# Transformer block: masked attention with spatial distance bias, then an MLP

A Trainium2 kernel in raw Bass, and a series of changes to it. Each change is traced through the code, then its result is given.

`build_block` runs one transformer block over 16 batches, with five engine programs that walk the same slot numbers from `FIRST_SLOT` to `LAST_SLOT`. The sync queue issues loads, transposing copies and stores; TensorE multiplies fp16 high and low parts in three passes; ScalarE, VectorE and GpSimd split, normalise and evacuate. Semaphores alone order the engines, and `Gate` emits a wait only when its value exceeds the largest one already awaited for that semaphore on that queue. Many steady buffers are rings in an SBUF arena, while buffers such as `row_q`, `row_kv`, `rows_1`, `sq` and the mask tiles are placed with an explicit `off` over other tensors. Those shared bytes are safe only where one owner's last use is ordered before the next owner's write.

## The inputs

The reference program's inputs, by name, type and shape:

~~~text
x: float32 [16, 256, 512]
ctx_1024: float32 [16, 256, 512]
fside_BxSx2_0: float32 [16, 256, 2]
fside_BxS2x2_0: float32 [16, 256, 2]
mask_BxS2_bf1: bool [16, 256]
L0_xattn_q_norm_g: float32 [512]
L0_xattn_q_norm_b: float32 [512]
L0_xattn_kv_norm_g: float32 [512]
L0_xattn_kv_norm_b: float32 [512]
L0_xattn_in_proj_w: float32 [1536, 512]
L0_xattn_in_proj_b: float32 [1536]
L0_xattn_out_proj_w: float32 [512, 512]
L0_xattn_out_proj_b: float32 [512]
L0_xattn_spatial_scale: float32 [16]
L0_xattn_spatial_offset: float32 [16]
L0_xattn_mlp_norm_g: float32 [512]
L0_xattn_mlp_norm_b: float32 [512]
L0_xattn_mlp_w1: float32 [2048, 512]
L0_xattn_mlp_b1: float32 [2048]
L0_xattn_mlp_w2: float32 [512, 2048]
L0_xattn_mlp_b2: float32 [512]
~~~

## The kernel

This version passes the check below. Parts that the changes do not touch are left out, as marked.

~~~python
import itertools
from contextlib import ExitStack
import concourse.bass as bass
from concourse import mybir
F32 = mybir.dt.float32
F16 = mybir.dt.float16
U8 = mybir.dt.uint8
ALU = mybir.AluOpType
ACT = mybir.ActivationFunctionType
AX = mybir.AxisListType
P = 128
LN_EPS = 1e-05
TINY = 1e-20
HI, LO = 0, 1
PASSES = ((HI, HI), (HI, LO), (LO, HI))
W_SCALE = 2.0 ** 10
W_SCALE_WIDE = 2.0 ** 14
A_SCALE = 2.0 ** 10
H_SCALE = 2.0 ** 10
P_SCALE = 2.0 ** 14
class Gate:
    def __init__(self, engine):
        self.engine, self.reached = engine, {}
    def wait_ge(self, sem, value):
        if value > self.reached.get(id(sem), 0):
            self.reached[id(sem)] = value
            self.engine.wait_ge(sem, value)
def due(slot, first, every, count):
    k, rest = divmod(slot - first, every)
    return (k,) if rest == 0 and 0 <= k < count else ()
def build_block(nc, x, ctx, tok_xy, q_xy, mask, w_qkv, w_o, w_1, w_2, cols, b_o, b_2, sp_scale, sp_offset, out, w2_dram):
    B, L, D = x.shape
    T = ctx.shape[1]
    H = sp_scale.shape[1]
    HD = D // H
    FF = w_1.shape[1]
    KT = D // P
    LC, TC = L // P, T // P
    HG, HPG = H // 4, 4
    MT = FF // P
    N_ITEMS = B * H
    N_HG = B * HG
    N_TILES = B * LC
    SCORE_SCALE = float(HD) ** -0.5
    assert (B, L, T, D, HD, KT, HG, MT) == (16, 256, 256, 512, 32, 4, 4, 16)
    es = ExitStack()
    with es:
        ARENA, ARENA_END = 16512, 229344
        at, top = {}, [ARENA]
        def sb(name, shape, dt, off=None):
            size = mybir.dt.size(dt)
            for n in shape[1:]:
                size *= n
            if off is None:
                off = top[0]
                top[0] += (size + 31) // 32 * 32
                assert top[0] <= ARENA_END, (name, top[0])
            at[name] = off
            return nc.alloc_sbuf_tensor_at(name, shape, dt, offset=off)
        SOFT_RING, NAT_RING, PT_RING, STACK_RING, DIST_RING, X1_RING, U_RING, HID_RING, W2_RING = 6, 4, 6, 2, 2, 6, 2, 2, 3
        CH, XT_RING, C_STAGES = 4, 3, 3
# ... lines 62 to 99 left out
        raw = sb("raw", [P, 4, D], F32)
        x1_n = sb("x1_n", [P, D], F32)
        x_nat = sb("x_nat", [P, 2, 2, D], F16)
        xT = sb("xT", [P, XT_RING, 2, 2 * KT, P], F16)
# ... lines 104 to 111 left out
        attnT = sb("attnT", [P, 2, 2, HG, L], F16)
        x1 = sb("x1", [P, X1_RING, D], F32)
        h_nat = sb("h_nat", [P, 2, 2, D], F16)
        hT = sb("hT", [P, 2, 2, 2 * KT, P], F16)
        u = sb("u", [P, U_RING, CH, L], F32)
        hid = sb("hid", [P, HID_RING, CH, 2, L], F16)
        w_stage = [sb(f"w_stage{i}", [P, KT, D], F32, at["w_1"] + i * KT * D * 4) for i in range(4)]
        c_stage = [sb(f"c_stage{i}", [P, KT, D], F32, off) for i, off in enumerate((at["u"], at["hid"], at["hT"]))]
        square_out = sb("square_out", [P, KT * D], F32, at["x1"])
        mask_f32 = sb("mask_f32", [B, T], F32, at["x1"] + (KT + 1) * D * 4 + 4 * T)
        sq = sb("sq", [P, LC, T], F32, at["x1_n"])
        row_kv = sb("row_kv", [1, D], F32, at["x1"] + KT * D * 4)
        row_q = sb("row_q", [1, D], F32, at["x1_n"])
        rows_1 = sb("rows_1", [P, D], F32, at["x1"] + (KT + 1) * D * 4)
        bias_v = sb("bias_v", [P, KT, P], F32, at["x1"] + KT * D * 4)
        mask_u8 = sb("mask_u8", [B, T], U8, at["x1"] + (KT + 1) * D * 4)
        cols_sq = sb("cols_sq", [P, cols.shape[1]], F32, at["x1"] + (KT + 1) * D * 4 + T)
        mask_row = sb("mask_row", [B, T], F16, at["x1"] + (KT + 1) * D * 4 + 2 * T)
        def bank(name):
            return es.enter_context(nc.psum_tensor(name, [P, 512], F32))
        ps_s = bank("ps_s")
        ps_pv = bank("ps_pv")
        ps_qk = bank("ps_qk")
        ps_vo = bank("ps_vo")
        ps_up = [bank("ps_up0"), bank("ps_up1")]
        ps_down = [bank("ps_down0"), bank("ps_down1")]
        def sem(name):
            return es.enter_context(nc.semaphore(name))
        def sems(name, count):
            return [sem(f"{name}{i}") for i in range(count)]
        DMA = 16
        G_Q, B_Q, G_KV, B_KV, B_IN, G_M, B_M, B_1 = 0, 4, 8, 12, 16, 28, 32, 36
        SEC_Q, SEC_K, SEC_V, SEC_O = range(4)
        ITEM, GROUP, BATCH = 1, HPG, H
        W1, W2 = range(2)
        N_CHUNKS = MT // CH
        FIRST = 32
        def by_scalar(i):
            return i < FIRST and i % 2 == 1
        def n_phi(i):
            return i + 1 - min(i + 1, FIRST) // 2
        UP = 31
        DOWN = UP + 6
        N_STEPS = B * MT
        FIRST_SLOT, LAST_SLOT = -32, DOWN + N_STEPS + 4
# ... lines 157 to 176 left out
        s_mkept, s_tv, s_brow, s_bcol, s_brow_o, s_bo_all = sem("s_mkept"), sem("s_tv"), sem("s_brow"), sem("s_bcol"), sem("s_brow_o"), sem("s_bo_all")
        s_row, s_rowd, s_rowd_1 = sem("s_row"), sems("s_rowd", 3), sem("s_rowd_1")
        ID_ONES, ID_HALF, ID_FILL, ID_STACK = 1, 3, 4, 5
        AT = {SEC_K: 0, SEC_Q: 1, SEC_V: 2, SEC_O: 3}
        N_W, AT_W1, AT_W2 = 12, 4, 8
        WSQ = (KT, 2 * KT, 2 * KT + 1, 2 * KT + 2)
        BIAS_K, BIAS_Q, BIAS_V, BIAS_1 = 2, 4, 5, 6
        GS = list(itertools.accumulate((2, 4, 1, 2) + (1, 1, 1, 2) + (1, 1, 1, 1)))
        GS_ALL = GS[-1] + 2
        GAINED_Q = GS[0] + 2
        TOTAL = (-30, -28, -4, 0) + tuple(range(0, 32, 4))
        NORM = (-28, -25, -3, 0) + tuple(range(1, 33, 4))
        GAIN = (-27, -24, -3, 1) + tuple(range(2, 34, 4))
        ROW_K, ROW_Q, ROW_V, ROW_1 = 1, 2, 3, 4
        def n_piece(n, k):
            return 4 + KT * n + k + 1
        def n_hi(w, k):
            return KT * w + k + 1
        def n_tile(b, n):
            return 4 * b + n + 1
        def n_half(b, tt):
            return 2 * b + tt + 1
        def n_pair(b, which):
            return 2 * b + which + 1
        def n_qk(G, which):
            return 2 * G + which + 1
        def n_stack(G):
            return 5 * DMA * (G // STACK_RING + 1)
        def n_pt(i):
            return DMA * (i // PT_RING + 1)
        QK_PROJ = -7
        V_PROJ, O_PROJ, H_APPLY = (0, 4), (23, 25), (25, 27)
# ... lines 209 to 224 left out
        MIX = {0: 0, 1: 1, 2: 0, 4: 2, 5: 2, 6: 2, 7: 2}
        def of_tensor(w):
            return slice(13 + w, 14 + w)
        fill = attnT[:, 0, HI, 0:2, :]
        mask_kept = stack[97:97 + B, 0, 0, 0, :]
        def pair(which):
            return slice(2 * which, 2 * which + 2)
        def at_tile(slot, steady, *early):
            for b, slots in enumerate(early):
                yield from ((b, n) for n in range(4) if slot == slots[n])
            for n in range(4):
                for b in due(slot, steady[n] + BATCH * len(early), BATCH, B - len(early)):
                    yield b + len(early), n
        def at_pair(slot, steady, *early):
            for b, slots in enumerate(early):
                yield from ((b, which) for which in range(2) if slot == slots[which])
            for which in range(2):
                for b in due(slot, steady[which] + BATCH * len(early), BATCH, B - len(early)):
                    yield b + len(early), which
# ... lines 244 to 248 left out
        def xT_of(b, which):
            return xT[:, (2 * b + which) % XT_RING, :, :, :]
# ... lines 251 to 254 left out
        def qk_bias(G, which):
            sec = SEC_Q if which else SEC_K
            return bias_qkv[:, sec * KT + G % HG:sec * KT + G % HG + 1]
# ... lines 258 to 265 left out
        def staged(n, k):
            return c_stage[n % C_STAGES][:, k, :]
        def n_staged(n):
            return DMA * (n // C_STAGES + 1)
        def w2_stage(s):
            return w_2_sb[:, s % W2_RING, :, :].bitcast(F32).rearrange("p w n -> p (w n)")
        def sync_program(engine):
# ... lines 273 to 279 left out
            def stack_copies(G):
                b, ring = G // HG, G % STACK_RING
                gate.wait_ge(s_qklo, n_qk(G, 1))
                gate.wait_ge(s_score, 4 * (G - STACK_RING) + 4)
                gate.wait_ge(s_mkept, DMA)
                gate.wait_ge(s_id, ID_STACK)
                for j in range(HPG):
                    src = qk_parts[32 * j:32 * j + 32, :, :, :].rearrange("p r w l -> p r (w l)")
                    dst = stack[0:96, ring, j, :, :].rearrange("p w l -> p (w l)")
                    e.dma_start(dst, src).then_inc(s_stack[ring], DMA)
                src = mask_kept[b:b + 1, :].rearrange("p (o t) -> p o t", o=1).to_broadcast([1, HPG, T])
                e.dma_start(stack[96:97, ring, :, 1, :], src).then_inc(s_stack[ring], DMA)
# ... lines 292 to 297 left out
            def bias_turn(sec):
                gate.wait_ge(s_row, AT[sec] + 1)
                e.dma_start(bias_qkv[:, sec * KT:(sec + 1) * KT], (row_q if sec == SEC_Q else row_kv)[:]).then_inc(s_rowd[sec], DMA)
            def bias_turn_1():
                gate.wait_ge(s_row, ROW_1)
                for c in range(N_CHUNKS):
                    e.dma_start(bias_1[:, c * CH:(c + 1) * CH], rows_1[32 * c:32 * c + 1, :]).then_inc(s_rowd_1, DMA)
            def keep_mask():
                gate.wait_ge(s_mrow, 2)
                e.dma_start(mask_kept, mask_row[:]).then_inc(s_mkept, DMA)
# ... lines 308 to 315 left out
            def h_turn(b, tt):
                gate.wait_ge(s_hlo, n_half(b, tt))
                gate.wait_ge(s_m1, MT * (b - 1))
                gate.wait_ge(s_wlo, n_piece(2 * N_CHUNKS - 3, KT - 1))
                e.dma_start_transpose(hT[:, b % 2, tt, :, :], h_nat[:, tt, :, :].rearrange("p w d -> p (w d)")).then_inc(s_ht[tt], DMA)
            def load_residual(t):
                ring = t % X1_RING
# ... lines 323 to 326 left out
                gate.wait_ge(s_store[ring], DMA * (t // X1_RING))
                e.dma_start(x1[:, ring, :], x_rows[t]).then_inc(s_res[ring], DMA)
            def load_w2(s):
                ring = s % W2_RING
# ... lines 331 to 333 left out
            def store_out(t):
                gate.wait_ge(s_out, t + 1)
                e.dma_start(out_rows[t], x1[:, t % X1_RING, :]).then_inc(s_store[t % X1_RING], DMA)
            def load_weight(sec):
                e.dma_start(w_stage[sec][:], w_src(sec)).then_inc(s_w[sec - SEC_V], DMA)
            def load_quarters(sec):
                for k in range(KT):
                    e.dma_start(w_stage[sec][:, k, :], w_src(sec)[:, k, :]).then_inc((s_wk if sec == SEC_K else s_wq)[k], DMA)
            def load_chunk(n, k):
                if n >= C_STAGES:
# ... lines 344 to 353 left out
            def load_mask():
                e.dma_start(mask_u8[:], mask).then_inc(s_mask, DMA)
            def load_out_bias():
                e.dma_start(b_o_sb[:], b_o.to_broadcast([P, D])).then_inc(s_bo, DMA)
            def load_mlp_bias():
                e.dma_start(b_2_sb[:], b_2.to_broadcast([P, D])).then_inc(s_b2, DMA)
            for slot in range(FIRST_SLOT, LAST_SLOT + 1):
                if slot == -32:
                    e.dma_start(cols_sb[:], cols).then_inc(s_cols, DMA)
                for sec, at_slot in ((SEC_K, -31), (SEC_Q, -29)):
                    if slot == at_slot:
                        load_quarters(sec)
                for sec, at_slot in ((SEC_V, -25), (SEC_O, -14)):
                    if slot == at_slot:
                        load_weight(sec)
                if slot == -28:
                    load_small()
                    load_mask()
                    load_coordinates(0)
                if slot == 0:
                    load_out_bias()
                if slot == 6:
                    load_mlp_bias()
                for sec, at_slot in ((SEC_K, -25), (SEC_Q, -24), (SEC_V, -1)):
                    if slot == at_slot:
                        bias_turn(sec)
                if slot == 18:
                    bias_turn_1()
                if slot == -4:
                    keep_mask()
                for G in due(slot, QK_PROJ + 4, GROUP, N_HG):
                    stack_copies(G)
                for i in due(slot, 4, ITEM, N_ITEMS):
                    p_turn(i)
                for b, n in at_tile(slot, (-18, -17, -9, -8), (-27, -26, -20, -19), (5, 6, 8, 9), (14, 15, 23, 24)):
                    x_turn(b, n)
                for tt in range(LC):
                    for b in due(slot, H_APPLY[tt] + 2, BATCH, B):
                        h_turn(b, tt)
                for s in due(slot, 20, ITEM, MT):
                    store_w2(s)
                for s in due(slot, DOWN - 2, ITEM, N_STEPS):
                    load_w2(s)
                for b, n in at_tile(slot, (-33, -32, -21, -20), (-32, -32, -30, -30), (-2, -1, 2, 3), (6, 7, 11, 12)):
                    load_tile(b, n)
                for b in after_first(slot, -4, 1):
# ... lines 400 to 410 left out
        def tensor_program(engine):
            e, gate = engine, Gate(engine)
            def weight_bias(sec):
                gate.wait_ge(s_cols, DMA)
                b_ln = B_Q if sec == SEC_Q else B_KV
                if sec == SEC_V:
                    gate.wait_ge(s_row, ROW_K)
                for k in range(KT):
                    if sec == SEC_V:
                        gate.wait_ge(s_w[0], DMA)
                    else:
                        gate.wait_ge((s_wk if sec == SEC_K else s_wq)[k], DMA)
                    mm = e.matmul(ps_bias[sec][0:1, :], cols_sb[:, b_ln + k:b_ln + k + 1], w_stage[sec][:, k, :],
                                  start=(k == 0), stop=(k == KT - 1))
                mm.then_inc(s_brow)
# ... lines 426 to 437 left out
            def column_totals():
                gate.wait_ge(s_colsum, 1)
                gate.wait_ge(s_id, ID_ONES)
                e.matmul(ps_tot[:, 0:13], one[:].to_broadcast([P, P]), sums[:, 0:13], start=True, stop=True).then_inc(s_tot)
            def total(w):
                gate.wait_ge(s_mix, 4)
                gate.wait_ge(s_n2, w)
                factors = (mix[:, MIX[w]:MIX[w] + 1] if w in MIX else one[:]).to_broadcast([P, P])
                if w in (AT[SEC_V], AT[SEC_O]):
                    gate.wait_ge(s_wsq, WSQ[w])
                    squares = sums[:, of_tensor(w)]
# ... lines 449 to 458 left out
            def qk_project():
                for G in range(N_HG):
                    b, hg = divmod(G, HG)
                    for which, sec in ((0, SEC_K), (1, SEC_Q)):
                        for tt in range(LC):
                            gate.wait_ge(s_xt[2 * which + tt], DMA * (b + 1))
                        gate.wait_ge(s_qklo, n_qk(G, which) - 1)
                        gate.wait_ge(s_wlo, AT[sec] + 1)
                        for k in range(KT):
                            for wp, xp in PASSES:
                                last = (k, wp, xp) == (KT - 1,) + PASSES[-1]
                                mm = e.matmul(ps_qk[:, which * L:(which + 1) * L], w_sec[sec][:, wp, k, hg * P:(hg + 1) * P],
                                              xT_of(b, which)[:, :, xp * KT + k, :], start=(k, wp, xp) == (0, 0, 0), stop=last)
                                if last:
                                    mm.then_inc(s_qk)
                                yield
            def vo_project():
                for use in vo_uses:
                    kind, b, tt = use
                    if kind == "v":
                        gate.wait_ge(s_xt[tt], DMA * (b + 1))
                        gate.wait_ge(s_wlo, AT[SEC_V] + 1)
                    else:
                        gate.wait_ge(s_alo, 4 * b + 4)
                        gate.wait_ge(s_wlo, AT[SEC_O] + 1)
                    gate.wait_ge(*vo_empty(use))
                    for k in range(KT):
                        for xp, wp in PASSES:
                            first, last = (k, xp, wp) == (0, 0, 0), (k, xp, wp) == (KT - 1,) + PASSES[-1]
                            if kind == "v":
                                mm = e.matmul(ps_vo[:], xT_of(b, 0)[:, tt, xp * KT + k, :],
                                              w_sec[SEC_V][:, wp, k, :], start=first, stop=last)
                            else:
                                mm = e.matmul(ps_vo[:], attnT[:, b % 2, xp, k, tt * P:(tt + 1) * P],
                                              w_sec[SEC_O][:, wp, k, :], start=first, stop=last)
                            if last:
                                mm.then_inc(s_v if kind == "v" else s_o)
                            yield
            def scores(i):
                ring, j = (i // 4) % STACK_RING, i % 4
                gate.wait_ge(s_stack[ring], n_stack(i // 4))
                gate.wait_ge(s_max, 2 * (i - 1) + 2)
                for lc in range(LC):
                    mm = e.matmul(ps_s[:, lc * T:(lc + 1) * T], stack[0:97, ring, j, 0, lc * P:(lc + 1) * P],
                                  stack[0:97, ring, j, 1, :], start=True, stop=True)
                mm.then_inc(s_score)
# ... lines 505 to 545 left out
            def clear_rows():
                e.matmul(ps_bias_1[:], w_sec[SEC_K][:, HI, 0, 0:P], w_sec[SEC_K][:, HI, 0, :], start=True, stop=True)
            def warm(count):
                gate.wait_ge(s_id, ID_FILL)
                for _ in range(count):
                    e.matmul(ps_pv[:], fill[:, 0, 0:P], fill, start=True, stop=True)
            def keep_busy(bank, count):
                if bank is ps_down[0]:
                    gate.wait_ge(s_bo_all, 1)
                gate.wait_ge(s_wlo, AT[SEC_K] + 1)
                for _ in range(count):
                    e.matmul(bank[:], w_sec[SEC_K][:, HI, 0, 0:P], w_sec[SEC_K][:, HI, 0, :], start=True, stop=True)
            STEPS = KT * len(PASSES)
            SLOT_STEPS = 14
            VO_FILL = 6
            qk, vo, vo_ready = qk_project(), vo_project(), 0
            for slot in range(FIRST_SLOT, LAST_SLOT + 1):
                for at_slot, count in ((-32, 10), (-30, 1), (-28, 1), (-8, 12), (-6, 6)):
                    if slot == at_slot:
                        warm(count)
                if slot == -32:
                    column_totals()
                if -1 <= slot < UP:
                    scores(slot + 1)
                for sec, at_slot in ((SEC_K, -31), (SEC_Q, -29), (SEC_V, -3)):
                    if slot == at_slot:
                        weight_bias(sec)
                if slot == 0:
                    clear_rows()
                if slot == 4:
                    value_bias_out()
                for s in due(slot, UP, ITEM, N_STEPS):
                    mlp_up(s)
                for which in range(2):
                    for G in due(slot, QK_PROJ + 2 * which, GROUP, N_HG):
                        for _ in range(STEPS):
                            next(qk)
# ... lines 583 to 605 left out
        def scalar_program(engine):
# ... lines 607 to 610 left out
            def quarter_squares(sec):
                for k in range(KT):
                    gate.wait_ge((s_wk if sec == SEC_K else s_wq)[k], DMA)
                    gate.wait_ge(s_wsq, KT * AT[sec] - KT + k + 1)
                    e.activation(square_out[:, k * D:(k + 1) * D], w_stage[sec][:, k, :], ACT.Square,
                                 accum_out=w_ssq[:, AT[sec], k:k + 1]).then_inc(s_wsq)
            def weight_square(sec):
                w = AT[sec]
                gate.wait_ge(s_w[sec - SEC_V], DMA)
                gate.wait_ge(s_wsq, WSQ[w - 1])
                e.activation(square_out[:], w_stage[sec][:].rearrange("p k n -> p (k n)"), ACT.Square,
# ... lines 622 to 624 left out
                gate.wait_ge(s_row, ROW_Q)
                gate.wait_ge(s_wh, KT * n + k)
                e.activation(ps_down[1][:], staged(n, k), ACT.Square, accum_out=ssq[:, KT * n + k:KT * n + k + 1]).then_inc(s_wh)
            def by_column(row):
                return row.rearrange("p (q m) -> p m q", m=KT)
            def bias_row(sec):
                gate.wait_ge(s_brow, AT[sec] + 1)
                if sec == SEC_V:
                    gate.wait_ge(s_rowd[SEC_K], DMA)
                e.activation(by_column((row_q if sec == SEC_Q else row_kv)[:]), ps_bias[sec][0:1, :].rearrange("p (m q) -> p m q", m=KT), ACT.Copy).then_inc(s_row)
            def bias_rows_1():
                gate.wait_ge(s_brow, 3 + N_CHUNKS)
                gate.wait_ge(s_mkept, DMA)
                gate.wait_ge(s_colsum, 1)
                e.activation(by_column(rows_1[0:97, :]), ps_bias_1[0:97, :].rearrange("p (m q) -> p m q", m=KT), ACT.Copy).then_inc(s_row)
            def weight_hi(sec, pieces):
                gate.wait_ge(s_gs, GAINED_Q if sec == SEC_Q else GS[AT[sec]])
                for k in pieces:
                    scale = factor[:, 2:3] if sec == SEC_O else gain[:, sec, k:k + 1]
                    e.activation(w_sec[sec][:, HI, k, :], w_stage[sec][:, k, :], ACT.Copy, scale=scale).then_inc(s_whi)
            def w1_hi(c, k):
                gate.wait_ge(s_gs, GS[AT_W1 + c])
                gate.wait_ge(s_wlo, 2)
                gate.wait_ge(s_brow, 2)
                e.activation(w_1_sb[:, HI, k, c * D:(c + 1) * D], staged(c, k), ACT.Copy, scale=gain_1[:, c, k:k + 1]).then_inc(s_whi)
# ... lines 650 to 654 left out
            def v_hi(b, tt):
                gate.wait_ge(s_v, n_half(b, tt))
                gate.wait_ge(s_pv, 4 * (b - 2) + 4)
                e.activation(v_parts[:, b % 2, tt, HI, :], ps_vo[:], ACT.Copy).then_inc(s_vhi)
# ... lines 659 to 678 left out
                e.activation(p_nat[:, nat, HI, :, :], soft[:, ring, :, :], ACT.Copy).then_inc(s_phi_odd)
            def attn_hi(G):
                b, hg = divmod(G, HG)
                gate.wait_ge(s_pv, G + 1)
                gate.wait_ge(s_o, n_half(b - 2, 1))
                e.activation(attnT[:, b % 2, HI, hg, :], ps_pv[:, 0:L], ACT.Copy, scale=1.0 / P_SCALE).then_inc(s_ahi)
            def dist_square(b, c):
                gate.wait_ge(s_xy, DMA * (b + 1))
                gate.wait_ge(s_cst, 1)
                gate.wait_ge(s_bias, H * (b - DIST_RING + 1))
                gate.wait_ge(s_d2, b)
                gate.wait_ge(s_hlo, 2 * (b - 2))
                gate.wait_ge(s_rowd[SEC_Q], DMA)
                for lc in range(LC):
                    dst = (dist[:, b % DIST_RING, lc, :], sq[:, lc, :])[c]
                    col = (b * LC + lc) * 2 + c
                    e.activation(dst, tok_rows[:, c, :], ACT.Square, bias=q_neg[:, col:col + 1]).then_inc(s_sq)
            def dist_sqrt(b):
                gate.wait_ge(s_d2, b + 1)
                d = dist[:, b % DIST_RING, :, :]
                e.activation(d, d, ACT.Sqrt).then_inc(s_dist)
            def up_out(s):
                chunk, i = divmod(s, CH)
                gate.wait_ge(s_m1, s + 1)
                gate.wait_ge(s_hidlo, chunk - U_RING + 1)
# ... lines 704 to 712 left out
            for slot in range(FIRST_SLOT, LAST_SLOT + 1):
# ... lines 714 to 722 left out
                    if by_scalar(i):
                        p_hi_odd(i)
                for i in due(slot, 0, ITEM, N_ITEMS):
                    exps(i)
                for G in due(slot, 10, GROUP, N_HG):
                    if slot < UP:
                        attn_hi(G)
                for s in due(slot, UP, ITEM, N_STEPS):
                    up_out(s)
                for tt in range(TC):
                    for b in due(slot, V_PROJ[tt] + 2, BATCH, B):
                        v_hi(b, tt)
                for sec, at_slot in ((SEC_K, -26), (SEC_Q, -24), (SEC_V, -2)):
                    if slot == at_slot:
                        bias_row(sec)
                if slot == 17:
                    bias_rows_1()
                for sec, at_slot in ((SEC_K, -25), (SEC_Q, -20), (SEC_V, -3)):
                    if slot == at_slot:
                        weight_hi(sec, range(KT))
                for half_of in due(slot, 1, ITEM, 2):
                    weight_hi(SEC_O, range(2 * half_of, 2 * half_of + 2))
                for sec, at_slot in ((SEC_K, -31), (SEC_Q, -30)):
                    if slot == at_slot:
                        quarter_squares(sec)
                for sec, at_slot in ((SEC_V, -6), (SEC_O, -2)):
                    if slot == at_slot:
                        weight_square(sec)
                for c in range(2):
# ... lines 752 to 767 left out
        def vector_program(engine):
# ... lines 769 to 778 left out
            def square_norm(w):
                gate.wait_ge(s_tot, w + 2)
                mine, square = norm2[:, w:w + 1], ps_tot[:, of_tensor(w)]
                if w in MIX:
                    bias = {AT[s]: s for s in (SEC_K, SEC_Q, SEC_V)}.get(w, 5 + w - AT_W1)
                    gate.wait_ge(s_mix, 4)
                    e.tensor_scalar(mine, square, bias_d[:, bias:bias + 1], TINY, ALU.add, ALU.max).then_inc(s_n2)
                else:
                    e.tensor_scalar(mine, square, TINY, None, ALU.max).then_inc(s_n2)
            def gains(w):
# ... lines 789 to 792 left out
                if w < AT[SEC_O]:
                    sec = {AT[s]: s for s in (SEC_K, SEC_Q, SEC_V)}[w]
                    g = G_Q if sec == SEC_Q else G_KV
                    e.tensor_scalar(gain[:, sec, :], cols_sb[:, g:g + KT], my_inv, W_SCALE, ALU.mult, ALU.mult).then_inc(s_gs)
                    if sec != SEC_V:
                        e.tensor_scalar(b_scale[:, sec:sec + 1], my_inv, A_SCALE, None, ALU.mult).then_inc(s_gs)
                elif w == AT[SEC_O]:
                    e.tensor_scalar(factor[:, 2:3], my_inv, W_SCALE_WIDE, None, ALU.mult).then_inc(s_gs)
                    e.scalar_tensor_tensor(out=factor[:, 3:4], in0=mine, scalar=1.0 / (A_SCALE * W_SCALE_WIDE),
                                           in1=norm[:, AT[SEC_V]:AT[SEC_V] + 1], op0=ALU.mult, op1=ALU.mult).then_inc(s_gs)
                elif w < AT_W2:
                    c = w - AT_W1
# ... lines 805 to 810 left out
            def score_factors():
                key, query = slice(AT[SEC_K], AT[SEC_K] + 1), slice(AT[SEC_Q], AT[SEC_Q] + 1)
                e.scalar_tensor_tensor(out=factor[:, 0:1], in0=norm[:, query], scalar=-SCORE_SCALE / A_SCALE ** 2,
                                       in1=norm[:, key], op0=ALU.mult, op1=ALU.mult).then_inc(s_gs)
                e.scalar_tensor_tensor(out=factor[:, 1:2], in0=inv[:, query], scalar=A_SCALE ** 2 / SCORE_SCALE,
                                       in1=inv[:, key], op0=ALU.mult, op1=ALU.mult).then_inc(s_gs)
# ... lines 817 to 824 left out
            def hidden_scales():
                gate.wait_ge(s_pow, N_W + 1)
                e.reciprocal(inv[:, N_W:N_W + 1], norm[:, N_W:N_W + 1]).then_inc(s_invw)
                gate.wait_ge(s_invw, N_W + 1)
                e.tensor_scalar(hid_scale[:], norm[:, AT_W2:N_W], inv[:, N_W:N_W + 1], A_SCALE, ALU.mult, ALU.mult).then_inc(s_gs)
                e.tensor_scalar(factor[:, 4:5], norm[:, N_W:N_W + 1], 1.0 / (A_SCALE * W_SCALE_WIDE), None, ALU.mult).then_inc(s_gs)
            def small_negate():
                gate.wait_ge(s_small, 3 * DMA)
                e.tensor_scalar(q_neg[:], q_neg[:], -1.0, None, ALU.mult).then_inc(s_cst)
            def small_scale():
                gate.wait_ge(s_gs, GS[AT[SEC_Q]])
                e.tensor_scalar(scale_neg[:], scale_neg[:], factor[:, 1:2], -1.0, ALU.mult, ALU.mult).then_inc(s_cst)
                e.tensor_scalar(offset_sb[:], offset_sb[:], factor[:, 1:2], None, ALU.mult).then_inc(s_cst)
            def bias_column(sec):
                part = slice(sec * KT, (sec + 1) * KT)
                gate.wait_ge(s_rowd[sec], DMA)
                e.tensor_tensor(bias_qkv[:, part], bias_qkv[:, part], cols_sb[:, B_IN + sec * KT:B_IN + (sec + 1) * KT], ALU.add).then_inc(s_bcol)
                gate.wait_ge(s_bcol, 2 * AT[sec] + 1)
                gate.wait_ge(s_gs, GAINED_Q if sec == SEC_Q else GS[AT[sec]])
                e.tensor_scalar(bias_qkv[:, part], bias_qkv[:, part], b_scale[:, sec:sec + 1], None, ALU.mult).then_inc(s_bcol)
            def bias_v_spread():
                gate.wait_ge(s_rowd[SEC_V], DMA)
                gate.wait_ge(s_wsq, WSQ[3])
                part = slice(SEC_V * KT, (SEC_V + 1) * KT)
                e.tensor_tensor(bias_qkv[:, part], bias_qkv[:, part], cols_sb[:, B_IN + SEC_V * KT:B_IN + (SEC_V + 1) * KT],
                                ALU.add).then_inc(s_tv)
                gate.wait_ge(s_tv, 1)
                e.tensor_copy(bias_v[:], bias_qkv[:, part].rearrange("p (k o) -> p k o", o=1).to_broadcast([P, KT, P])).then_inc(s_bcol)
# ... lines 853 to 859 left out
            def weight_lo(sec, pieces):
                for k in pieces:
                    gate.wait_ge(s_whi, n_hi(AT[sec], k))
                    scale = factor[:, 2:3] if sec == SEC_O else gain[:, sec, k:k + 1]
                    sub = e.scalar_tensor_tensor(out=w_sec[sec][:, LO, k, :], in0=w_stage[sec][:, k, :], scalar=scale,
                                                 in1=w_sec[sec][:, HI, k, :], op0=ALU.mult, op1=ALU.subtract)
                    if k == KT - 1:
                        sub.then_inc(s_wlo)
# ... lines 868 to 874 left out
            def w2_lo(s):
                c, m = divmod(s, CH)
                gate.wait_ge(s_whi, n_hi(AT_W2, s))
                e.scalar_tensor_tensor(out=w_2_sb[:, s % W2_RING, LO, :], in0=staged(N_CHUNKS + c, m), scalar=w_2_scale[:, c:c + 1],
                                       in1=w_2_sb[:, s % W2_RING, HI, :], op0=ALU.mult, op1=ALU.subtract).then_inc(s_wlo)
            def masks():
                gate.wait_ge(s_mask, DMA)
                e.tensor_scalar(mask_f32[:], mask_u8[:], 0.0, -3.0e38, ALU.is_equal, ALU.mult).then_inc(s_mrow)
                gate.wait_ge(s_mrow, 1)
                e.tensor_scalar(mask_row[:], mask_f32[:], 3.0e38, None, ALU.mult).then_inc(s_mrow)
# ... lines 885 to 896 left out
            def x_lo(b, n):
                gate.wait_ge(s_xhi, n_tile(b, n))
                e.tensor_tensor(x_nat[:, n % 2, LO, :], raw[:, n, :], x_nat[:, n % 2, HI, :], ALU.subtract).then_inc(s_xlo)
            def h_lo(b, tt):
                gate.wait_ge(s_hhi, n_half(b, tt))
                e.tensor_tensor(h_nat[:, tt, LO, :], x1_n[:], h_nat[:, tt, HI, :], ALU.subtract).then_inc(s_hlo)
            def v_lo(b, tt):
                hi, lo = [v_parts[:, b % 2, tt, part, :] for part in (HI, LO)]
# ... lines 905 to 910 left out
            def score_max(i):
# ... lines 912 to 914 left out
                gate.wait_ge(s_exp, 2 * (i - SOFT_RING) + 2)
                gate.wait_ge(s_gs, GS[AT[SEC_Q]])
                for lc in range(LC):
                    e.tensor_tensor_reduce(soft[:, ring, lc, :], ps_s[:, lc * T:(lc + 1) * T], soft[:, ring, lc, :], factor[:, 0:1],
# ... lines 919 to 943 left out
            def add_residual(b, tt):
                t = 2 * b + tt
                tile = x1[:, t % X1_RING, :]
                gate.wait_ge(s_o, t + 1)
                gate.wait_ge(s_xbo, t + 1)
                gate.wait_ge(s_gs, GS[AT[SEC_O]])
                e.scalar_tensor_tensor(out=tile, in0=ps_vo[:], scalar=factor[:, 3:4], in1=tile, op0=ALU.mult, op1=ALU.add).then_inc(s_x1)
            def h_stats(b, tt):
                t = 2 * b + tt
                gate.wait_ge(s_x1, t + 1)
                gate.wait_ge(s_hag, t - 1)
                e.bn_stats(stats[:, 4 + tt, :], x1[:, t % X1_RING, :]).then_inc(s_hst)
                gate.wait_ge(s_hst, t + 1)
                gate.wait_ge(s_hap, t - 1)
# ... lines 958 to 965 left out
            def mlp_out(t):
                tile = x1[:, t % X1_RING, :]
                gate.wait_ge(s_m2, MT * (t // 2 + 1))
                gate.wait_ge(s_xb2, t + 1)
                e.scalar_tensor_tensor(out=tile, in0=ps_down[t % 2][:], scalar=factor[:, 4:5], in1=tile, op0=ALU.mult, op1=ALU.add).then_inc(s_out)
            for slot in range(FIRST_SLOT, LAST_SLOT + 1):
# ... lines 972 to 975 left out
                for k in due(slot, 2, 2, N_ITEMS // 2):
                    inverse(k)
                for b, n in at_tile(slot, (-30, -29, -17, -17), (-30, -30, -28, -28), (1, 2, 4, 4), (9, 10, 15, 15)):
                    norm_stats(b, n)
                    norm_aggregate(b, n)
# ... lines 981 to 983 left out
                    mix_columns()
                for w in range(N_W):
                    if slot == NORM[w]:
                        square_norm(w)
                    if slot == GAIN[w]:
                        gains(w)
                if slot == 31:
                    hidden_norm()
                if slot == 33:
                    hidden_scales()
                if slot == -26:
                    small_negate()
                if slot == -21:
                    bias_column(SEC_K)
                if slot == -5:
                    bias_column(SEC_Q)
                    masks()
                    score_factors()
                if slot == 3:
                    bias_v_spread()
                if slot == 5:
                    bias_out()
                if slot == 21:
                    bias1_columns()
                for tt in range(LC):
                    for b in due(slot, O_PROJ[tt] + 2, BATCH, B):
                        add_residual(b, tt)
                        h_stats(b, tt)
                    for b in due(slot, DOWN + MT, BATCH, B):
# ... lines 1013 to 1020 left out
                    small_scale()
                for G in due(slot, 10, GROUP, N_HG):
                    if slot >= UP:
                        attn_lo(G)
                for chunk in due(slot, UP + CH + 1, CH, B * N_CHUNKS):
                    hid_lo(chunk)
                for sec, pieces, at_slot in ((SEC_K, range(1), -26), (SEC_K, range(1, KT), -25), (SEC_Q, range(KT), -20),
                                            (SEC_V, range(KT), -3)):
                    if slot == at_slot:
                        weight_lo(sec, pieces)
                for half_of in due(slot, 1, ITEM, 2):
                    weight_lo(SEC_O, range(2 * half_of, 2 * half_of + 2))
                for b, n in at_tile(slot, (-19, -18, -10, -9), (-30, -28, -25, -24), (4, 5, 7, 8), (13, 14, 22, 23)):
                    x_lo(b, n)
                for tt in range(LC):
                    for b in due(slot, H_APPLY[tt] + 1, BATCH, B):
                        h_lo(b, tt)
                    for b in due(slot, V_PROJ[tt] + 2, BATCH, B):
                        v_lo(b, tt)
                for step in due(slot, 3, ITEM, MT):
                    w1_lo(*divmod(step, KT))
                for s in due(slot, 19, ITEM, MT):
                    w2_lo(s)
                for i in due(slot, 3, ITEM, N_ITEMS):
                    if by_scalar(i):
# ... lines 1046 to 1049 left out
        def gpsimd_program(engine):
            e, gate = engine, Gate(engine)
            def norm_root(w):
                gate.wait_ge(s_n2, w + 1 if w < N_W else N_W + 4)
                gate.wait_ge(s_id, ID_HALF)
                e.tensor_tensor(norm[:, w:w + 1], norm2[:, w:w + 1], half[:, 0, 0:1], ALU.pow).then_inc(s_pow)
            def norm_rstd(b, which):
                gate.wait_ge(s_ve, n_pair(b, which))
                gate.wait_ge(s_id, ID_HALF)
                gate.wait_ge(s_ap, n_tile(b - 1, 2 * which + 1))
                e.tensor_tensor(rstd[:, pair(which)], var_eps[:, pair(which)], half[:, 1, 0:2], ALU.pow).then_inc(s_rs)
# ... lines 1061 to 1065 left out
            def norm_apply(b, n):
                gate.wait_ge(s_rs, n_pair(b, n // 2))
                e.tensor_scalar(shift[:, n:n + 1], mean_var[:, n, 0:1], rstd[:, n:n + 1], -1.0, ALU.mult, ALU.mult).then_inc(s_sh)
                gate.wait_ge(s_sh, n_tile(b, n))
                e.tensor_scalar(raw[:, n, :], raw[:, n, :], rstd[:, n:n + 1], shift[:, n:n + 1], ALU.mult, ALU.add).then_inc(s_ap)
            def h_apply(b, tt):
# ... lines 1072 to 1076 left out
                gate.wait_ge(s_hsh, t + 1)
                e.tensor_scalar(x1_n[:], x1[:, t % X1_RING, :], rstd[:, 4 + tt:5 + tt], shift[:, 4 + tt:5 + tt], ALU.mult, ALU.add).then_inc(s_hap)
            def x_hi(b, n):
                gate.wait_ge(s_ap, n_tile(b, n))
                if n < 2:
                    gate.wait_ge(s_xt[n + 2], DMA * b)
                else:
                    gate.wait_ge(s_xt[n - 2], DMA * (b + 1))
                e.tensor_scalar(x_nat[:, n % 2, HI, :], raw[:, n, :], 1.0, 1.0, ALU.mult, ALU.mult).then_inc(s_xhi)
            def h_hi(b, tt):
                gate.wait_ge(s_hap, n_half(b, tt))
                gate.wait_ge(s_ht[tt], DMA * b)
                e.tensor_scalar(h_nat[:, tt, HI, :], x1_n[:], 1.0, 1.0, ALU.mult, ALU.mult).then_inc(s_hhi)
            def dist_sum(b):
                gate.wait_ge(s_sq, 4 * b + 4)
# ... lines 1092 to 1121 left out
            def add_b_o(t):
                tile = x1[:, t % X1_RING, :]
                gate.wait_ge(s_res[t % X1_RING], DMA * (t // X1_RING + 1))
                gate.wait_ge(s_bo_all, 1)
                e.tensor_tensor(tile, tile, b_o_sb[:], ALU.add).then_inc(s_xbo)
            def add_b_2(t):
                tile = x1[:, t % X1_RING, :]
                gate.wait_ge(s_hap, t + 1)
                gate.wait_ge(s_b2, DMA)
# ... lines 1131 to 1135 left out
            e.memset(fill, 1.0).then_inc(s_id)
            gate.wait_ge(s_id, ID_FILL)
            e.memset(stack[96:97, :, :, 0, :], 1.0).then_inc(s_id)
            gate.wait_ge(s_id, ID_STACK)
            for slot in range(FIRST_SLOT, LAST_SLOT + 1):
                for w in range(AT_W1):
                    if slot == NORM[w]:
                        norm_root(w)
                if slot == 32:
                    norm_root(N_W)
                for b, which in at_pair(slot, (-28, -16), (-30, -28), (3, 5), (11, 16)):
                    norm_rstd(b, which)
                for b, n in at_tile(slot, (-27, -24, -16, -15), (-30, -29, -28, -25), (3, 4, 5, 6), (11, 12, 16, 17)):
                    norm_apply(b, n)
                for b, n in at_tile(slot, (-20, -19, -11, -10), (-30, -29, -28, -25), (3, 4, 6, 7), (12, 13, 21, 22)):
                    x_hi(b, n)
                for tt in range(LC):
                    for b in due(slot, H_APPLY[tt] + 1, BATCH, B):
                        h_hi(b, tt)
                for i in due(slot, -2, ITEM, N_ITEMS):
                    bias_tile(i)
                for i in due(slot, 2, ITEM, N_ITEMS):
                    if by_scalar(i):
                        p_normalise(i)
                    else:
                        p_hi(i)
                for w in range(AT_W1, N_W):
# ... lines 1163 to 1184 left out
def kernel(**inputs):
# ... lines 1186 to 1190 left out
    B, L, D = x.shape
    def columns(v):
        return v.reshape(-1, P).T
# ... lines 1194 to 1212 left out
    for name, v in lay.items():
        arrays[f"in_{name}"] = np.ascontiguousarray(v)
        aps.append(nc.dram_tensor(f"in_{name}", v.shape, mybir.dt.from_np(v.dtype), kind="ExternalInput").ap())
    out = nc.dram_tensor("out_0", x.shape, F32, kind="ExternalOutput").ap()
    x1 = nc.dram_tensor("x1_scratch", (B * L // P, P, D), F32).ap()
    build_block(nc, *aps, out, x1)
    return run_bass_kernel_spmd(nc, [arrays], core_ids=[0]).results[0]["out_0"]
~~~

## The check

Each version is built for the chip and then run in the instruction-level simulator with its race detector on. The run must end, and the outputs must be finite and agree with the reference within bounds. A version can fail by a data race (a PSUM bank conflict among them), a semaphore race, a deadlock, NaN or inf, wrong values, a read of memory that it has not written, or a refusal by the build. The simulator fills memory that was never written with NaN and refuses most reads of bytes that still belong to an earlier tile.

## Change 1, to the kernel above

~~~diff
--- before.py
+++ after.py
@@ -121,7 +121,7 @@
         mask_f32 = sb("mask_f32", [B, T], F32, at["x1"] + (KT + 1) * D * 4 + 4 * T)
         sq = sb("sq", [P, LC, T], F32, at["x1_n"])
         row_kv = sb("row_kv", [1, D], F32, at["x1"] + KT * D * 4)
-        row_q = sb("row_q", [1, D], F32, at["x1_n"])
+        row_q = sb("row_q", [1, D], F32, at["h_nat"])
         rows_1 = sb("rows_1", [P, D], F32, at["x1"] + (KT + 1) * D * 4)
         bias_v = sb("bias_v", [P, KT, P], F32, at["x1"] + KT * D * 4)
         mask_u8 = sb("mask_u8", [B, T], U8, at["x1"] + (KT + 1) * D * 4)
@@ -374,12 +374,12 @@
                     load_out_bias()
                 if slot == 6:
                     load_mlp_bias()
-                for sec, at_slot in ((SEC_K, -25), (SEC_Q, -24), (SEC_V, -1)):
+                for sec, at_slot in ((SEC_K, -25), (SEC_Q, -24), (SEC_V, 0)):
                     if slot == at_slot:
                         bias_turn(sec)
                 if slot == 18:
                     bias_turn_1()
-                if slot == -4:
+                if slot == -25:
                     keep_mask()
                 for G in due(slot, QK_PROJ + 4, GROUP, N_HG):
                     stack_copies(G)
@@ -560,14 +560,14 @@
             VO_FILL = 6
             qk, vo, vo_ready = qk_project(), vo_project(), 0
             for slot in range(FIRST_SLOT, LAST_SLOT + 1):
-                for at_slot, count in ((-32, 10), (-30, 1), (-28, 1), (-8, 12), (-6, 6)):
+                for at_slot, count in ((-32, 10), (-30, 1), (-28, 1), (-8, 12), (-6, 8)):
                     if slot == at_slot:
                         warm(count)
                 if slot == -32:
                     column_totals()
                 if -1 <= slot < UP:
                     scores(slot + 1)
-                for sec, at_slot in ((SEC_K, -31), (SEC_Q, -29), (SEC_V, -3)):
+                for sec, at_slot in ((SEC_K, -31), (SEC_Q, -29), (SEC_V, -2)):
                     if slot == at_slot:
                         weight_bias(sec)
                 if slot == 0:
@@ -634,6 +634,7 @@
                 e.activation(by_column((row_q if sec == SEC_Q else row_kv)[:]), ps_bias[sec][0:1, :].rearrange("p (m q) -> p m q", m=KT), ACT.Copy).then_inc(s_row)
             def bias_rows_1():
                 gate.wait_ge(s_brow, 3 + N_CHUNKS)
+                gate.wait_ge(s_rowd[SEC_Q], DMA)
                 gate.wait_ge(s_mkept, DMA)
                 gate.wait_ge(s_colsum, 1)
                 e.activation(by_column(rows_1[0:97, :]), ps_bias_1[0:97, :].rearrange("p (m q) -> p m q", m=KT), ACT.Copy).then_inc(s_row)
@@ -993,11 +994,11 @@
                     hidden_scales()
                 if slot == -26:
                     small_negate()
+                    masks()
                 if slot == -21:
                     bias_column(SEC_K)
                 if slot == -5:
                     bias_column(SEC_Q)
-                    masks()
                     score_factors()
                 if slot == 3:
                     bias_v_spread()
@@ -1030,7 +1031,7 @@
                         weight_lo(sec, pieces)
                 for half_of in due(slot, 1, ITEM, 2):
                     weight_lo(SEC_O, range(2 * half_of, 2 * half_of + 2))
-                for b, n in at_tile(slot, (-19, -18, -10, -9), (-30, -28, -25, -24), (4, 5, 7, 8), (13, 14, 22, 23)):
+                for b, n in at_tile(slot, (-19, -18, -10, -9), (-30, -28, -26, -24), (4, 5, 7, 8), (13, 14, 22, 23)):
                     x_lo(b, n)
                 for tt in range(LC):
                     for b in due(slot, H_APPLY[tt] + 1, BATCH, B):
@@ -1145,9 +1146,9 @@
                     norm_root(N_W)
                 for b, which in at_pair(slot, (-28, -16), (-30, -28), (3, 5), (11, 16)):
                     norm_rstd(b, which)
-                for b, n in at_tile(slot, (-27, -24, -16, -15), (-30, -29, -28, -25), (3, 4, 5, 6), (11, 12, 16, 17)):
+                for b, n in at_tile(slot, (-27, -24, -16, -15), (-30, -29, -28, -26), (3, 4, 5, 6), (11, 12, 16, 17)):
                     norm_apply(b, n)
-                for b, n in at_tile(slot, (-20, -19, -11, -10), (-30, -29, -28, -25), (3, 4, 6, 7), (12, 13, 21, 22)):
+                for b, n in at_tile(slot, (-20, -19, -11, -10), (-30, -29, -28, -26), (3, 4, 6, 7), (12, 13, 21, 22)):
                     x_hi(b, n)
                 for tt in range(LC):
                     for b in due(slot, H_APPLY[tt] + 1, BATCH, B):
~~~

Moves `row_q` from `x1_n` to `h_nat`, runs `masks` and `keep_mask` earlier and the `SEC_V` bias matmul and copy later, and retimes some early slots. Two things are to be checked: whether every write of `h_nat` by `h_hi` comes after the `SEC_Q` copy in `bias_turn` has read `row_q`, and whether the sync queue, held in `keep_mask` on `s_mrow`, waits only on work that can proceed without it.

`bias_turn(SEC_Q)` at sync slot -24 reads `row_q` and adds 16 to `s_rowd[SEC_Q]` on completion. The vector queue waits for that 16 in `bias_column(SEC_Q)` at slot -5, then issues `square_norm(2)` at `NORM[2]` = -3, the third increment of `s_n2`. GpSimd's `norm_root(2)` waits for `s_n2` >= 3 at slot -3. The first `h_hi` stands on that queue at slot `H_APPLY[0] + 1` = 26, so every `h_hi` write follows the copy.

`keep_mask` at sync slot -25 needs `s_mrow` = 2. Both increments come from `masks` at vector slot -26, which waits on `s_mask`, raised by `load_mask` at sync slot -28. `masks` stands before `x_lo(0, 2)` in that slot. The earlier `x_lo(0, 0)` and `x_lo(0, 1)` need `x_hi` calls whose `s_xt` waits are for 0. `x_hi(0, 2)` and `x_hi(0, 3)` need the `x_turn` calls of sync slots -27 and -26, both ahead of `keep_mask`. These waits lead only to earlier sync entries, so the queue moves on.

Verdict: it passes the check.

Result: the version passed the check.

## Change 2, on top of change 1

~~~diff
--- before.py
+++ after.py
@@ -121,7 +121,7 @@
         mask_f32 = sb("mask_f32", [B, T], F32, at["x1"] + (KT + 1) * D * 4 + 4 * T)
         sq = sb("sq", [P, LC, T], F32, at["x1_n"])
         row_kv = sb("row_kv", [1, D], F32, at["x1"] + KT * D * 4)
-        row_q = sb("row_q", [1, D], F32, at["h_nat"])
+        row_q = sb("row_q", [1, D], F32, at["h_nat"] + D * 4)
         rows_1 = sb("rows_1", [P, D], F32, at["x1"] + (KT + 1) * D * 4)
         bias_v = sb("bias_v", [P, KT, P], F32, at["x1"] + KT * D * 4)
         mask_u8 = sb("mask_u8", [B, T], U8, at["x1"] + (KT + 1) * D * 4)
@@ -374,7 +374,7 @@
                     load_out_bias()
                 if slot == 6:
                     load_mlp_bias()
-                for sec, at_slot in ((SEC_K, -25), (SEC_Q, -24), (SEC_V, 0)):
+                for sec, at_slot in ((SEC_K, -25), (SEC_Q, -24), (SEC_V, -1)):
                     if slot == at_slot:
                         bias_turn(sec)
                 if slot == 18:
@@ -689,7 +689,6 @@
                 gate.wait_ge(s_bias, H * (b - DIST_RING + 1))
                 gate.wait_ge(s_d2, b)
                 gate.wait_ge(s_hlo, 2 * (b - 2))
-                gate.wait_ge(s_rowd[SEC_Q], DMA)
                 for lc in range(LC):
                     dst = (dist[:, b % DIST_RING, lc, :], sq[:, lc, :])[c]
                     col = (b * LC + lc) * 2 + c
@@ -733,7 +732,7 @@
                 for tt in range(TC):
                     for b in due(slot, V_PROJ[tt] + 2, BATCH, B):
                         v_hi(b, tt)
-                for sec, at_slot in ((SEC_K, -26), (SEC_Q, -24), (SEC_V, -2)):
+                for sec, at_slot in ((SEC_K, -26), (SEC_Q, -24), (SEC_V, -1)):
                     if slot == at_slot:
                         bias_row(sec)
                 if slot == 17:
~~~

Puts `row_q` in the second half of `h_nat`, drops the `s_rowd[SEC_Q]` wait from `dist_square`, and places `bias_row(SEC_V)` and its `bias_turn` both at slot -1. Two things are to be checked: whether `sq` shares no bytes with `row_q` at its new place, and whether the sync queue's wait on `s_row` at slot -1 depends on nothing that it issues later.

`sq` takes `LC * T * 4` = 2048 bytes from `at["x1_n"]`, all of `x1_n`. `h_nat` holds 2 * 2 * 512 fp16 elements, 4096 bytes, in a range that `sb` reserved by advancing `top`. `row_q` at `at["h_nat"] + D * 4` fills bytes 2048 to 4096 of it and ends with the tensor. The two share nothing, so `dist_square` needs no order after the `row_q` copy.

`bias_turn(SEC_V)` at sync slot -1 waits for `s_row` >= 3. The third increment is `bias_row(SEC_V)` at scalar slot -1, which waits for `s_rowd[SEC_K]`, a DMA of sync slot -25, and for `s_brow` >= 3. That count comes from `weight_bias(SEC_V)` at tensor slot -2, which waits for `s_cols` (sync slot -32), `s_row` >= 1 (scalar slot -26) and `s_w[0]` (sync slot -25). Ahead of it, `qk_project` needs the batch 0 `x_turn` calls of sync slots -27, -26, -20 and -19. `scores(0)` comes after it, at tensor slot -1. Every DMA in the chain precedes the wait on sync.

Verdict: it passes the check.

Result: the version passed the check.

## Change 3, on top of change 1

~~~diff
--- before.py
+++ after.py
@@ -689,7 +689,6 @@
                 gate.wait_ge(s_bias, H * (b - DIST_RING + 1))
                 gate.wait_ge(s_d2, b)
                 gate.wait_ge(s_hlo, 2 * (b - 2))
-                gate.wait_ge(s_rowd[SEC_Q], DMA)
                 for lc in range(LC):
                     dst = (dist[:, b % DIST_RING, lc, :], sq[:, lc, :])[c]
                     col = (b * LC + lc) * 2 + c
@@ -733,7 +732,7 @@
                 for tt in range(TC):
                     for b in due(slot, V_PROJ[tt] + 2, BATCH, B):
                         v_hi(b, tt)
-                for sec, at_slot in ((SEC_K, -26), (SEC_Q, -24), (SEC_V, -2)):
+                for sec, at_slot in ((SEC_K, -26), (SEC_Q, -24), (SEC_V, -1)):
                     if slot == at_slot:
                         bias_row(sec)
                 if slot == 17:
@@ -1031,7 +1030,7 @@
                         weight_lo(sec, pieces)
                 for half_of in due(slot, 1, ITEM, 2):
                     weight_lo(SEC_O, range(2 * half_of, 2 * half_of + 2))
-                for b, n in at_tile(slot, (-19, -18, -10, -9), (-30, -28, -26, -24), (4, 5, 7, 8), (13, 14, 22, 23)):
+                for b, n in at_tile(slot, (-19, -18, -10, -9), (-30, -28, -25, -24), (4, 5, 7, 8), (13, 14, 22, 23)):
                     x_lo(b, n)
                 for tt in range(LC):
                     for b in due(slot, H_APPLY[tt] + 1, BATCH, B):
@@ -1146,9 +1145,9 @@
                     norm_root(N_W)
                 for b, which in at_pair(slot, (-28, -16), (-30, -28), (3, 5), (11, 16)):
                     norm_rstd(b, which)
-                for b, n in at_tile(slot, (-27, -24, -16, -15), (-30, -29, -28, -26), (3, 4, 5, 6), (11, 12, 16, 17)):
+                for b, n in at_tile(slot, (-27, -24, -16, -15), (-30, -29, -28, -25), (3, 4, 5, 6), (11, 12, 16, 17)):
                     norm_apply(b, n)
-                for b, n in at_tile(slot, (-20, -19, -11, -10), (-30, -29, -28, -26), (3, 4, 6, 7), (12, 13, 21, 22)):
+                for b, n in at_tile(slot, (-20, -19, -11, -10), (-30, -29, -28, -25), (3, 4, 6, 7), (12, 13, 21, 22)):
                     x_hi(b, n)
                 for tt in range(LC):
                     for b in due(slot, H_APPLY[tt] + 1, BATCH, B):
~~~

Drops the `s_rowd[SEC_Q]` wait from `dist_square`, runs `bias_row(SEC_V)` a slot later, and returns `norm_apply(0, 3)`, `x_hi(0, 3)` and `x_lo(0, 2)` to slot -25. Two things are to be checked: whether those tiles' steps in `raw` and `x_nat` stay ordered by `s_ap`, `s_xhi` and `s_xt` without a circular wait, and whether `dist_square` needs no order after the `row_q` copy.

`norm_apply(0, 3)` and `x_hi(0, 3)` now stand at GpSimd slot -25, and `x_lo(0, 2)` at vector slot -25. `x_hi(0, 3)` waits for `s_ap` >= 4 and for `s_xt[1]` >= 16, so `raw` is normalised and `x_turn(0, 1)` has read the shared half of `x_nat`. That turn is at sync slot -26, ahead of `keep_mask` at -25. `x_lo(0, 2)` waits for `s_xhi` >= 3, given by `x_hi(0, 2)` at GpSimd slot -28 after `s_xt[0]` >= 16 from sync slot -27.

`keep_mask` needs `masks` at vector slot -26, before `x_lo(0, 2)`. `norm_root(1)`, ahead of `x_hi(0, 3)`, needs `square_norm(1)`, which precedes `x_lo(0, 2)` within vector slot -25. Then `x_lo(0, 3)` at slot -24 gets its `s_xhi` = 4. The waits form no circle.

`dist_square` writes `sq`, 2048 bytes at `at["x1_n"]`. `row_q` lies in the first 2048 bytes of `h_nat`, a separate arena range. The copy of `row_q` and the write of `sq` touch different bytes and need no order.

Verdict: it passes the check.

Result: the version passed the check.

## Change 4, on top of change 2

~~~diff
--- before.py
+++ after.py
@@ -121,7 +121,7 @@
         mask_f32 = sb("mask_f32", [B, T], F32, at["x1"] + (KT + 1) * D * 4 + 4 * T)
         sq = sb("sq", [P, LC, T], F32, at["x1_n"])
         row_kv = sb("row_kv", [1, D], F32, at["x1"] + KT * D * 4)
-        row_q = sb("row_q", [1, D], F32, at["h_nat"] + D * 4)
+        row_q = sb("row_q", [1, D], F32, at["x1"] + (KT + 1) * D * 4)
         rows_1 = sb("rows_1", [P, D], F32, at["x1"] + (KT + 1) * D * 4)
         bias_v = sb("bias_v", [P, KT, P], F32, at["x1"] + KT * D * 4)
         mask_u8 = sb("mask_u8", [B, T], U8, at["x1"] + (KT + 1) * D * 4)
@@ -374,7 +374,7 @@
                     load_out_bias()
                 if slot == 6:
                     load_mlp_bias()
-                for sec, at_slot in ((SEC_K, -25), (SEC_Q, -24), (SEC_V, -1)):
+                for sec, at_slot in ((SEC_K, -25), (SEC_Q, -24), (SEC_V, 0)):
                     if slot == at_slot:
                         bias_turn(sec)
                 if slot == 18:
~~~

Moves `row_q` from `h_nat` to the bytes after `row_kv` in `x1`, and runs the `SEC_V` `bias_turn` one slot later. Two things are to be checked: whether `bias_row(SEC_Q)` writes `row_q` only after the last use of `mask_u8`, `mask_f32`, `mask_row` and `cols_sq` there, and whether `bias_rows_1` writes `rows_1` only after the `row_q` copy has finished.

`row_q` is 2048 bytes on partition 0 at `at["x1"] + (KT + 1) * D * 4`. `mask_u8` starts at the same byte, on partitions 0 to 15. `masks` reads it at vector slot -26 and signals `s_mrow`, which `keep_mask` awaits on the sync queue.

`bias_row(SEC_Q)` writes `row_q` at scalar slot -24. Its wait is `s_brow` >= 2, met by the `weight_bias` calls of tensor slots -31 and -29. Ahead of it, `weight_hi(SEC_K)` at slot -25 waits for `s_gs` >= `GS[0]` = 2, and both counts come from `gains(0)` at vector slot -27, before `masks`. The scalar write is thus ordered after `gains(0)` but not after the read of `mask_u8`. It also falls unordered on `mask_f32` and `mask_row`.

The second place holds: `bias_rows_1` keeps `gate.wait_ge(s_rowd[SEC_Q], DMA)`. The write over `mask_u8` is still a race, and can change the mask of batch 0.

Verdict: it fails with a data race.

Result: the version failed with a data race.

~~~text
RaceCondition: Single-core race (core 0)
WRITE(row_q_119) without proper synchronization with prior op READ(mask_u8_122) which is DVE instruction #23, but this WRITE is only synchronized with DVE instructions through #21.
Prior Instruction I-5073 : DVE TensorScalarPtr wait:S[s_mask]>=16 out=[dt.float32@mask_f32_116_set:[[256, 16], [1, 256]]] in=[dt.uint8@mask_u8_122_set:[[256, 16], [1, 256]], 0, -300000000000000000000000000000000000000] op0=AluOpType.is_equal reverse0=False op1=AluOpType.mult reverse1=False apply_transpose=False is_tensor_scalar_addr=False is_scalar_tensor_tensor=False is_tensor_tensor_scan=False negate_second_output=False  update:S[s_mrow]++1
[cut]
~~~

## Change 5, on top of change 1

This one passes the check and is taken as given; later changes start from it.

~~~diff
--- before.py
+++ after.py
@@ -689,7 +689,6 @@
                 gate.wait_ge(s_bias, H * (b - DIST_RING + 1))
                 gate.wait_ge(s_d2, b)
                 gate.wait_ge(s_hlo, 2 * (b - 2))
-                gate.wait_ge(s_rowd[SEC_Q], DMA)
                 for lc in range(LC):
                     dst = (dist[:, b % DIST_RING, lc, :], sq[:, lc, :])[c]
                     col = (b * LC + lc) * 2 + c
@@ -733,7 +732,7 @@
                 for tt in range(TC):
                     for b in due(slot, V_PROJ[tt] + 2, BATCH, B):
                         v_hi(b, tt)
-                for sec, at_slot in ((SEC_K, -26), (SEC_Q, -24), (SEC_V, -2)):
+                for sec, at_slot in ((SEC_K, -26), (SEC_Q, -24), (SEC_V, -1)):
                     if slot == at_slot:
                         bias_row(sec)
                 if slot == 17:
~~~

## Change 6, on top of change 5

~~~diff
--- before.py
+++ after.py
@@ -121,7 +121,7 @@
         mask_f32 = sb("mask_f32", [B, T], F32, at["x1"] + (KT + 1) * D * 4 + 4 * T)
         sq = sb("sq", [P, LC, T], F32, at["x1_n"])
         row_kv = sb("row_kv", [1, D], F32, at["x1"] + KT * D * 4)
-        row_q = sb("row_q", [1, D], F32, at["h_nat"])
+        row_q = sb("row_q", [1, D], F32, at["h_nat"] + D * 4)
         rows_1 = sb("rows_1", [P, D], F32, at["x1"] + (KT + 1) * D * 4)
         bias_v = sb("bias_v", [P, KT, P], F32, at["x1"] + KT * D * 4)
         mask_u8 = sb("mask_u8", [B, T], U8, at["x1"] + (KT + 1) * D * 4)
@@ -634,7 +634,6 @@
                 e.activation(by_column((row_q if sec == SEC_Q else row_kv)[:]), ps_bias[sec][0:1, :].rearrange("p (m q) -> p m q", m=KT), ACT.Copy).then_inc(s_row)
             def bias_rows_1():
                 gate.wait_ge(s_brow, 3 + N_CHUNKS)
-                gate.wait_ge(s_rowd[SEC_Q], DMA)
                 gate.wait_ge(s_mkept, DMA)
                 gate.wait_ge(s_colsum, 1)
                 e.activation(by_column(rows_1[0:97, :]), ps_bias_1[0:97, :].rearrange("p (m q) -> p m q", m=KT), ACT.Copy).then_inc(s_row)
~~~

Moves `row_q` to the second half of `h_nat` and drops the `s_rowd[SEC_Q]` wait from `bias_rows_1`. Two things are to be checked: whether the first `h_hi` write to that half is ordered after the `row_q` copy by the waits that remain, and whether `rows_1` shares no bytes with `row_q`, so that `bias_rows_1` needs no order after that copy.

The second half of `h_nat` is `h_nat[:, 1, :, :]`, and its first `h_hi` write is `h_hi(0, 1)` at GpSimd slot `H_APPLY[1] + 1` = 28. The `row_q` copy adds 16 to `s_rowd[SEC_Q]`, and `bias_column(SEC_Q)` holds the vector queue for that 16 at slot -5. After it, the vector queue issues `square_norm(2)` at slot -3 and `square_norm(3)` at slot 0, the third and fourth increments of `s_n2`. GpSimd's `norm_root(3)` at slot 0 waits for `s_n2` >= 4, 28 slots ahead of `h_hi(0, 1)` on the same queue. The write is ordered after the copy through the vector engine.

`rows_1` is 2048 bytes at `at["x1"] + (KT + 1) * D * 4`, the last sixth of `x1`. `row_q` is at `at["h_nat"] + D * 4`, in a range that `sb` reserved separately. What `rows_1` does cover is the mask strip, and `bias_rows_1` still has `gate.wait_ge(s_mkept, DMA)` for that. The dropped wait ordered nothing on shared bytes.

Verdict: it passes the check.

Result: the version passed the check.
